# A change to a kernel

A Trainium2 kernel in Tile. Each change is traced through the code before it is run; then its result is given, and at the end why.

## The inputs

From the reference program:

~~~python
kernel_name = 'mk_gnn_resnorm_d4_gnn_r8_2c6a7d'
~~~

The reference program's inputs, by name, type and shape:

~~~text
x: float32 [12500, 32]
src: int32 [400000]
dst: int32 [400000]
edge_attr_2: float32 [400000, 2]
edge_attr_3: float32 [400000, 3]
edge_attr_5: float32 [400000, 5]
edge_weight: float32 [400000]
edge_weight1: float32 [400000, 1]
L0_gnn_W: float32 [6, 8, 8]
L1_gnn_weight: float32 [4, 4, 32, 32]
L2_gnn_g: float32 [32, 96]
L2_gnn_mu: float32 [3, 2]
L2_gnn_sigma: float32 [3, 2]
L2_gnn_root: float32 [32, 32]
L2_gnn_bias: float32 [32]
L3_gnn_w1: float32 [1, 64]
L3_gnn_b1: float32 [64]
L3_gnn_w2: float32 [64, 384]
L3_gnn_b2: float32 [384]
~~~

## The kernel

This version passes the check below. Parts that the changes do not touch are left out, as marked.

~~~python
import math
from contextlib import ExitStack, nullcontext
import concourse.bass as bass
import concourse.tile as tile
from concourse import mybir
from concourse.bass import ds
from concourse.masks import make_identity
from concourse._compat import with_exitstack
F32 = mybir.dt.float32
I32 = mybir.dt.int32
AF = mybir.ActivationFunctionType
ALU = mybir.AluOpType
AX = mybir.AxisListType
DVE = mybir.EngineType.DVE
SP = mybir.EngineType.SP
PSUM = bass.MemoryType.PSUM
DRAM = bass.MemoryType.DRAM
P = 128
F = 32
T = 5
G = 25
W = 64
B = 5
Q = 4
BN = 16
S3 = 3
LAG = 2
V = 16
EPS_LN = 1e-5
COMBOS = [(0, 0, 0), (0, 1, 1), (1, 0, 1), (1, 1, 0), (1, 1, 1), (2, 1, 1)]
def split(n):
    p = max(d for d in range(1, P + 1) if n % d == 0)
    return p, n // p
@with_exitstack
def kernel_body(
    ctx: ExitStack,
    tc: tile.TileContext,
    x_in: bass.AP,
    src_t: bass.AP,
    dst_t: bass.AP,
    src_n: bass.AP,
    dst_n: bass.AP,
    sh_t: bass.AP,
    ea2_t: bass.AP,
    ew_n: bass.AP,
    w0: bass.AP,
    w1: bass.AP,
    l2_g: bass.AP,
    l2_mu: bass.AP,
    l2_sigma: bass.AP,
    l2_root: bass.AP,
    l2_bias: bass.AP,
    l3_w1: bass.AP,
    l3_b1: bass.AP,
    l3_w2: bass.AP,
    l3_b2: bass.AP,
    cg_rows: bass.AP,
    cg_coef: bass.AP,
    out: bass.AP,
):
    nc = tc.nc
    N = x_in.shape[0]
    NG = src_t.shape[0]
    GT = G * T
    NS = NG * G
    SE = T * P
    PB, NB = split(N)
    PQ, RQ = split(NS)
    const = ctx.enter_context(tc.tile_pool(name="const", bufs=1))
    dram = ctx.enter_context(tc.tile_pool(name="dram", bufs=1, space=DRAM))
    ident = const.tile([P, P], F32, name="ident")
    make_identity(nc, ident)
    iota_s = const.tile([P, W], F32, name="iota_s")
    nc.gpsimd.iota(
        iota_s, pattern=[[1, W]], base=0, channel_multiplier=0, allow_small_or_imprecise_dtypes=True
    )
    psc = ctx.enter_context(tc.tile_pool(name="psc", bufs=1, space=PSUM))
    consts = psc.tile([P, W + P], F32, name="consts")
    iota_w, before_p = consts[:, 0:W], consts[:, W : W + P]
    nc.vector.tensor_copy(iota_w, iota_s)
    past = const.tile([P, 1], F32, name="past")
    nc.gpsimd.iota(
        past, pattern=[[0, 1]], base=N, channel_multiplier=1, allow_small_or_imprecise_dtypes=True
    )
    before = const.tile([P, P], F32, name="before")
# ... lines 86 to 96 left out
    eps_ln = const.tile([P, 1], F32, name="eps_ln")
    nc.vector.memset(eps_ln, EPS_LN)
    nodes = ctx.enter_context(tc.tile_pool(name="nodes", bufs=1))
    x_cur = nodes.tile([PB, NB, F], F32, name="x_cur")
    src_c = nodes.tile([P, GT], I32, name="src_c")
    rel_c = nodes.tile([P, G, T], F32, name="rel_c")
    base_c = nodes.tile([1, G], I32, name="base_c")
    def from_rows(queue, out, in_):
        p = PB // 16 * 16
        queue.dma_start(out[:p], in_[:p])
        if p < PB:
            queue.dma_start(out[p:], in_[p:])
    layer0 = ctx.enter_context(ExitStack())
    acc0 = layer0.enter_context(tc.tile_pool(name="acc0", bufs=1)).tile([124, 2, N + W], F32, name="acc0")
    nc.vector.memset(acc0, 0.0)
    xgs0 = layer0.enter_context(tc.tile_pool(name="xgs0", bufs=3))
    base_i = const.tile([1, NS], I32, name="base_i")
    src_all = const.tile([P, NG, GT], I32, name="src_all")
    rel_all = const.tile([P, NG, GT], F32, name="rel_all")
    wins_i = const.tile([1, NG], I32, name="wins_i")
    wide_i = const.tile([1, 1], I32, name="wide_i")
    nc.sync.dma_start(src_all, src_t.rearrange("n p g -> p n g"))
    with tc.tile_pool(name="pre", bufs=1) as pre:
        low_d = dram.tile([NS], F32, name="low_d")
        win_d = dram.tile([NS], I32, name="win_d")
        low = pre.tile([PQ, RQ], F32, name="low")
        low_i = pre.tile([PQ, RQ], I32, name="low_i")
        high_i = pre.tile([PQ, RQ], I32, name="high_i")
        dst_v = dst_n.rearrange("(q r e) -> q r e", r=RQ, e=SE)
        d_i = pre.tile([PQ, RQ, SE], I32, name="d_i")
        from_rows(nc.sync, d_i, dst_v)
        nc.vector.tensor_reduce(low_i, d_i, AX.X, ALU.min)
        nc.vector.tensor_reduce(high_i, d_i, AX.X, ALU.max)
        nc.vector.tensor_copy(low, low_i)
        span = pre.tile([PQ, RQ], I32, name="span")
        nc.vector.tensor_tensor(span, high_i, low_i, ALU.subtract)
        win = pre.tile([PQ, RQ], I32, name="win")
# ... lines 134 to 139 left out
        base_bc = pre.tile([P, NS], F32, name="base_bc")
        nc.sync.dma_start(base_bc, low_row.to_broadcast([P, NS]))
        nc.vector.tensor_copy(base_i, base_bc[0:1, :])
        dst_all = pre.tile([P, NG, GT], I32, name="dst_all")
# ... lines 144 to 150 left out
        win_row = pre.tile([1, NG, G], I32, name="win_row")
        nc.sync.dma_start(win_row, win_d.rearrange("(a n g) -> a n g", a=1, g=G))
        win_f = pre.tile([1, NG], F32, name="win_f")
        nc.vector.tensor_reduce(win_f, win_row, AX.X, ALU.max)
        nc.vector.tensor_scalar(wins_i, win_f, 1.0, None, op0=ALU.max)
        wide = pre.tile([1, 1], F32, name="wide")
        nc.vector.tensor_reduce(wide, win_f, AX.X, ALU.max)
        nc.vector.tensor_scalar(wide_i, wide, 1.0, None, op0=ALU.min)
    NT = NG * GT
    NM = N // 2
    rel_d = dram.tile([NT * P], F32, name="rel_d")
    pair_d = dram.tile([NT], I32, name="pair_d")
    mw_d = dram.tile([NT], F32, name="mw_d")
    most_d = dram.tile([NG], F32, name="most_d")
    over_i = const.tile([1, 1], I32, name="over_i")
    more_i = const.tile([1, NG], I32, name="more_i")
    nid = const.tile([P, 2], F32, name="nid")
    pid = const.tile([P, 1], I32, name="pid")
    nc.gpsimd.iota(pid, pattern=[[0, 1]], base=0, channel_multiplier=1)
    nc.vector.tensor_scalar(pid, pid, 4, None, op0=ALU.logical_shift_right)
    for h in range(2):
        nc.vector.tensor_scalar(nid[:, h : h + 1], pid, 2.0, float(h), op0=ALU.mult, op1=ALU.add)
    wc0 = const.tile([P, 2, F], F32, name="wc0")
    wc1 = const.tile([Q * F, 16, F], F32, name="wc1")
    root = const.tile([Q * F, Q * F], F32, name="root")
# ... lines 176 to 179 left out
    wc2 = const.tile([96, F], F32, name="wc2")
    for k in range(3):
        nc.sync.dma_start(wc2[k * F : (k + 1) * F, :], l2_g[:, k * F : (k + 1) * F])
    bias_bc = const.tile([P, F], F32, name="bias_bc")
    nc.sync.dma_start(bias_bc, l2_bias.rearrange("(a o) -> a o", a=1).to_broadcast([P, F]))
    mu_bc = const.tile([P, 6], F32, name="mu_bc")
# ... lines 186 to 188 left out
    isg_bc = const.tile([P, 6], F32, name="isg_bc")
# ... lines 190 to 193 left out
    nc.vector.tensor_tensor(isg_bc, isg_bc, isg_bc, ALU.mult)
    nc.vector.tensor_scalar(isg_bc, isg_bc, 1e-15, None, op0=ALU.add)
    nc.vector.reciprocal(isg_bc, isg_bc)
    hw = const.tile([P, 1], F32, name="hw")
    hb = const.tile([P, 1], F32, name="hb")
    for h0 in (0, 64):
        nc.sync.dma_start(hw[h0 : h0 + 64], l3_w1.rearrange("a h -> h a"))
        nc.sync.dma_start(hb[h0 : h0 + 64], l3_b1.rearrange("(h a) -> h a", a=1))
    wr = const.tile([P, 3, 8, 16], F32, name="wr")
    b2r = const.tile([P, 3, 8, 16], F32, name="b2r")
    wc3 = const.tile([80, F], F32, name="wc3")
    wc3s = const.tile([P, F], F32, name="wc3s")
    nc.vector.memset(wc3, 0.0)
    nc.vector.memset(wc3s, 0.0)
    for f in range(3):
        nc.sync.dma_start(wc3[24 * f : 24 + 24 * f, 8:F], ident[0:24, 0:24])
    nc.sync.dma_start(wc3[72:80, 0:8], ident[0:8, 0:8])
    nc.vector.tensor_reduce(
        wc3s[:, 0:8], ident.rearrange("p (u j) -> p u j", j=16), AX.X, ALU.add
    )
    cent = const.tile([P, 4], F32, name="cent")
    for k in range(4):
        nc.vector.memset(cent[:, k : k + 1], -1.0 + 2.0 * k / 3.0)
    with (
        tc.tile_pool(name="wpre", bufs=1) as wpre,
        tc.tile_pool(name="wps", bufs=2, space=PSUM) as wps,
    ):
        rows = wpre.tile([8, 248], F32, name="rows")
        nc.sync.dma_start(rows, cg_rows)
        coef = wpre.tile([P, 2, 6, 3], F32, name="coef")
        nc.sync.dma_start(coef, cg_coef.rearrange("c p i k -> p c i k"))
        wm = wpre.tile([8, 6, 8], F32, name="wm")
        nc.sync.dma_start(wm, w0.rearrange("i m o -> m i o"))
        nc.vector.memset(wc0, 0.0)
        for c, n in ((0, 124), (1, 124)):
            pw = wps.tile([P, 6, 8], F32, name="pw")
            nc.tensor.matmul(
                pw[:n].rearrange("p i o -> p (i o)"),
                rows[:, c * 124 : c * 124 + n],
                wm.rearrange("m i o -> m (i o)"),
                start=True,
                stop=True,
            )
            we = wpre.tile([P, 6, 8], F32, name="we")
            nc.vector.tensor_copy(we[:n], pw[:n])
            for idx, (_, _, lo) in enumerate(COMBOS):
                for k in range(3 if lo else 1):
                    to = wc0[:n, c, 8 + k : F : 3] if lo else wc0[:n, c, 0:8]
                    nc.vector.scalar_tensor_tensor(
                        to, we[:n, idx, :], coef[:n, c, idx, k : k + 1], to, op0=ALU.mult, op1=ALU.add
                    )
        w2s = wpre.tile([P, 384], F32, name="w2s")
        b2s = wpre.tile([P, 384], F32, name="b2s")
# ... lines 247 to 251 left out
        ca = 0.5 / math.sqrt(math.pi)
        c0 = ca / math.sqrt(3.0)
        c1 = 1.0 / math.sqrt(8.0 * math.pi)
        c2 = 1.0 / math.sqrt(24.0 * math.pi)
        tmp = wpre.tile([P, 8, 8], F32, name="tmp")
        for w, r in ((w2s, wr), (b2s, b2r)):
            r00 = w[:, 0:64].rearrange("h (u v) -> h u v", v=8)
            r01 = w[:, 64:128].rearrange("h (u v) -> h u v", v=8)
# ... lines 260 to 263 left out
            nc.vector.scalar_tensor_tensor(
                r[:, 0, :, 8:16], r11[:, 0], n1 * c0, tmp, op0=ALU.mult, op1=ALU.add
            )
            nc.vector.tensor_scalar(tmp, r11[:, 2], -n1 * c2, None, op0=ALU.mult)
            nc.vector.tensor_scalar(r[:, 1, :, 0:8], r11[:, 1], n1 * c1, None, op0=ALU.mult)
            nc.vector.scalar_tensor_tensor(
                r[:, 1, :, 8:16], r11[:, 0], n1 * c0, tmp, op0=ALU.mult, op1=ALU.add
            )
            nc.vector.tensor_scalar(r[:, 2, :, 0:8], r00, n0 * ca, None, op0=ALU.mult)
            nc.vector.tensor_scalar(r[:, 2, :, 8:16], r01, n0 * ca, None, op0=ALU.mult)
    from_rows(nc.sync, x_cur, x_in.rearrange("(p c) f -> p c f", c=NB))
    x_dram = [x_in, None] + [dram.tile([N, F], F32, name=f"x{i}") for i in (2, 3)]
    hot_d = dram.tile([NS, P, T, W], F32, name="hot_d")
    fr_d = dram.tile([NG, P, GT * 9], F32, name="fr_d")
    basis_d = dram.tile([NG, 16, GT, P], F32, name="basis_d")
    y_d = dram.tile([NM + 8, 16, 2 * F], F32, name="y_d")
    sums = [dram.tile([N + P, F], F32, name=f"sums{t}") for t in range(T)]
    ZC = max(d for d in range(1, 513) if (N + P) * F // P % d == 0)
    def edge_pass(layer, pools, acc, prepare, product, chunks, xg_psum=False):
        io, work, ps_agg, ps_x, xgs = pools
        nch = len(chunks)
        rows = chunks[0][1] - chunks[0][0]
        def begin(i):
            rel = rel_all[:, i, :].rearrange("p (g t) -> p g t", t=T)
            return src_all[:, i, :], rel, base_i[:, i * G : (i + 1) * G], prepare(i, True)
        batch = [None]
        def gathered(s, begun):
            if not xg_psum:
                xg = work.tile([P, T, F], F32, name="xg", bufs=6)
            else:
                if s % B == 0:
                    batch[0] = xgs.tile([P, B, T, F], F32, name="xg", bufs=3)
                xg = batch[0][:, s % B]
            src = begun[0]
            for t in range(T):
                nc.gpsimd.indirect_dma_start(
                    out=xg[:, t, :],
                    out_offset=None,
                    in_=x_dram[layer],
                    in_offset=bass.IndirectOffsetOnAxis(
                        ap=src[:, s * T + t : s * T + t + 1], axis=0
                    ),
                )
            return xg
        def one_hot(i, s, begun, first):
            hot = work.tile([P, T, W], F32, name="hot", bufs=8 if layer == 0 else 4)
            kept = hot_d[ds(i * G + s, 1)].rearrange("a p t w -> (a p) t w")
            if first and layer == 3:
                nc.sync.dma_start(hot, kept)
                return hot
            nc.vector.tensor_tensor(
                hot,
                iota_w[:, None, :].to_broadcast([P, T, W]),
                begun[1][:, s, :, None].to_broadcast([P, T, W]),
                ALU.is_equal,
            )
            if first and layer == 0:
                nc.sync.dma_start(kept, hot)
            return hot
        if layer == 3:
            agg3 = ps_agg.tile([P, 2, W], F32, name="agg3")
            nc.vector.memset(agg3, 0.0)
        def aggregate3(msg_big, hot):
            msg, big = msg_big
            by_tile = big.rearrange("p (t o) u j -> p t o (u j)", o=4)
            for t in range(S3):
                nc.tensor.matmul(
                    agg3[:, 1, :], by_tile[:, t, 3, :], hot[:, t, :], start=(t == 0), stop=(t == S3 - 1)
                )
            for k, t in enumerate([*range(S3, T), *range(S3)]):
                n = 72 if t < S3 else 80
                nc.tensor.matmul(
                    agg3[:n, 0, :],
                    msg[:, t, 24 : 24 + n],
                    hot[:, t, :],
                    start=(k == 0),
                    stop=(k == T - 1),
                    skip_group_check=True,
                )
            return agg3
        def aggregate(prod, hot):
            if layer == 3:
                return aggregate3(prod, hot)
            agg = ps_agg.tile([rows, nch, W], F32, name="agg")
            for c, (a, b) in enumerate(chunks):
                for t in range(T):
                    nc.tensor.matmul(
                        agg[:, c, :],
                        prod[:, t, a:b],
                        hot[:, t, :],
                        start=(t == 0),
                        stop=(t == T - 1),
                    )
            return agg
        def add_up(s, begun, agg, adds):
            with tc.issue_after(adds[-1].ins) if adds else nullcontext():
                at = nc.values_load(
                    begun[2][0:1, s : s + 1],
                    engines=[DVE],
                    min_val=0,
                    max_val=N,
                    skip_runtime_bounds_check_because="a target's index or N, by the min below",
                )
            cols = acc[:, :, ds(at, W)]
            adds.append(nc.vector.tensor_tensor(cols, cols, agg, ALU.add))
        def run(groups, first=True):
            adds, sums = [], []
            for i, s, begun in groups:
                xg = gathered(s, begun)
                if xg_psum:
                    xp = ps_x.tile([P, T, F], F32, name="xp")
                    nc.scalar.copy(xp, xg)
                    xg = xp
                hot = one_hot(i, s, begun, first)
                prod, made = product(begun[3], i, s, xg)
                sums.append((s, begun, aggregate(prod, hot)))
                if len(sums) > LAG:
                    add_up(*sums.pop(0), adds)
                    tc.add_manual_dep(
# ... lines 383 to 386 left out
                        ),
                        reason="order of VectorE's work",
                    )
            for sum_ in sums:
                add_up(*sum_, adds)
        def run_ahead(groups, first=True):
            front, radial, multiply, reduce = product
            groups = iter(groups)
            adds = []
            def begin_group(g):
                if g is None:
                    return None
                i, s, begun = g
                hot = one_hot(i, s, begun, first)
                st = front(begun[3], i, s, gathered(s, begun))
                return g, hot, st, radial(st)
            ahead = begin_group(next(groups, None))
            last = None
            while ahead:
                (i, s, begun), hot, st, pr = ahead
                big = multiply(st, pr)
                ahead = begin_group(next(groups, None))
                red = reduce(st, big)
                if last:
                    add_up(*last, adds)
                last = s, begun, aggregate(red, hot)
            add_up(*last, adds)
        if isinstance(product, tuple):
            run = run_ahead
        def turns():
            begun = begin(0)
            for i in range(NG):
                now = begun
                for s in range(G):
                    if s == G // 2 and i + 1 < NG:
                        begun = begin(i + 1)
                    yield i, s, now
        run(turns())
        wide = nc.values_load(
            wide_i[0:1, 0:1],
            min_val=0,
            max_val=1,
            skip_runtime_bounds_check_because="0 or 1, by the min above",
        )
        with tc.If(wide > 0):
# ... lines 432 to 451 left out
    def by_rows(ps, sb, cols, name):
        px = ps.tile([Q * F, P], F32, name=f"px_{name}")
        nc.tensor.transpose(
            px[:, :PB], cols.rearrange("p c f -> p (c f)"), ident[:PB, :PB]
        )
        xT = sb.tile([Q * F, P], F32, name=f"xT_{name}")
        nc.scalar.copy(xT[:, :PB], px[:, :PB])
        return xT
    def node_pass(layer, acc=None, weights=None, own=None, more=None, bufs=2):
        with (
            tc.tile_pool(name=f"np{layer}", bufs=1) as npool,
            tc.tile_pool(name=f"npb{layer}", bufs=bufs) as nbp,
            tc.tile_pool(name=f"nps{layer}", bufs=2, space=PSUM) as nps,
            tc.tile_pool(name=f"npz{layer}", bufs=1, space=PSUM) as npz,
        ):
            if layer == 2:
                cnt = npool.tile([PB, NB, 1], F32, name="cnt")
# ... lines 469 to 474 left out
            for b0 in range(0, NB, BN):
# ... lines 476 to 478 left out
                z = nbp.tile([PB, BN, F], F32, name="z")[:, :n, :]
                if layer == 1:
                    for t in range(T):
                        part = nbp.tile([PB, BN, F], F32, name="part", bufs=2 * T)[:, :n, :]
# ... lines 483 to 489 left out
                else:
                    pz = npz.tile([PB, BN // Q, P], F32, name="pz")
                    for q in range(n // Q):
                        ps = nps.tile([P, P], F32, name="ps")
# ... lines 494 to 503 left out
                        sT = nbp.tile([P, P], F32, name="sT")
# ... lines 505 to 514 left out
                m = nbp.tile([PB, BN, 1], F32, name="m")[:, :n, :]
# ... lines 516 to 519 left out
                v = nbp.tile([PB, BN, 1], F32, name="v")[:, :n, :]
# ... lines 521 to 529 left out
    def layer_pools(es, layer, agg_bufs=3, x_bufs=2, xgs=None):
        io = es.enter_context(tc.tile_pool(name=f"io{layer}", bufs=2))
        work = es.enter_context(tc.tile_pool(name=f"work{layer}", bufs=2))
        ps_agg = es.enter_context(tc.tile_pool(name=f"agg{layer}", bufs=agg_bufs, space=PSUM))
        ps_x = es.enter_context(tc.tile_pool(name=f"xp{layer}", bufs=x_bufs, space=PSUM)) if x_bufs else None
        return io, work, ps_agg, ps_x, xgs or work
    if True:
      with ExitStack() as es:
        pools = layer_pools(es, 0, agg_bufs=4, xgs=xgs0)
        io, work = pools[:2]
        ps_b = es.enter_context(tc.tile_pool(name="psb", bufs=1, space=PSUM))
        def basis_rows(i):
            u = io.tile([P, GT, 2], F32, name="u")
            nc.sync.dma_start(u, ea2_t[i])
            d = io.tile([P, GT * 2, 4], F32, name="d", bufs=1)
# ... lines 545 to 553 left out
            basis = io.tile([P, GT * 16], F32, name="basis", bufs=1)
# ... lines 555 to 561 left out
            for b0 in range(0, GT, 32):
                pb = ps_b.tile([P, 4, P], F32, name="pb")
                bs = work.tile([P, 4, P], F32, name="bs", bufs=2)
# ... lines 565 to 579 left out
        def windows(i):
            t_i = io.tile([GT, P], I32, name="t_i", bufs=1)
            nc.sync.dma_start(t_i, dst_n.rearrange("(n q e) -> n q e", q=GT, e=P)[i])
            pair = io.tile([GT, 1], I32, name="pair", bufs=1)
            even = io.tile([GT, 1], I32, name="even", bufs=1)
            top = io.tile([GT, 1], I32, name="top", bufs=1)
# ... lines 586 to 591 left out
            rel_p = io.tile([GT, P], F32, name="rel_p", bufs=1)
# ... lines 593 to 598 left out
            mw = io.tile([GT, 1], F32, name="mw", bufs=1)
            nc.vector.tensor_copy(mw, top)
            nc.sync.dma_start(mw_d[turn].rearrange("(q r) -> q r", r=1), mw)
        def zero_fill(i):
            zero = io.tile([P, ZC], F32, name="zero", bufs=1)
            nc.vector.memset(zero, 0.0)
            if i < T:
                row = sums[i].rearrange("n f -> (n f)").rearrange("(p r c) -> p r c", p=P, c=ZC)
                nc.sync.dma_start(row, zero[:, None, :].to_broadcast([P, row.shape[1], ZC]))
            elif i == T:
                past_y = y_d[NM : NM + 8].rearrange("m k f -> (m k) f")
                nc.sync.dma_start(past_y, zero[:, 0 : 2 * F])
        def prepare0(i, first):
            sh = io.tile([P, GT, 9], F32, name="sh")
            nc.sync.dma_start(sh, sh_t[i])
            if first:
                basis_rows(i)
                windows(i)
                if 1 <= i <= T + 1:
                    zero_fill(i - 1)
            return sh
        def product0(sh, i, s, xg):
            prod = work.tile([P, T, 248], F32, name="prod")
# ... lines 622 to 636 left out
      with (
          tc.tile_pool(name="yio", bufs=4) as yio,
          tc.tile_pool(name="ypx", bufs=1, space=PSUM) as ypx,
          tc.tile_pool(name="ypy", bufs=3, space=PSUM) as ypy,
      ):
          def table(b0, b1):
              for c0 in range(b0, b1, Q):
                  xT = by_rows(ypx, yio, x_cur[:, c0 : c0 + Q, :], "y")
                  ys = yio.tile([PB, Q // 2, 16, 2, F], F32, name="ys")
                  for c in range(Q):
                      y = ypy.tile([PB, 16, F], F32, name="y")
# ... lines 648 to 666 left out
    def sums_of(es, layer, rows, side, pieces=1):
        pool = es.enter_context(tc.tile_pool(name=f"acc{layer}", bufs=1, side=side))
        return pool.tile([rows, pieces, N + W], F32, name=f"acc{layer}")
    layer2 = ctx.enter_context(ExitStack())
    acc2 = sums_of(layer2, 2, 97, "right")
    with ExitStack() as es:
        io = es.enter_context(tc.tile_pool(name="io1", bufs=2))
        one = es.enter_context(tc.tile_pool(name="one1", bufs=1))
        work = es.enter_context(tc.tile_pool(name="work1", bufs=2))
        ps_e = es.enter_context(tc.tile_pool(name="pse", bufs=2, space=PSUM))
        ps_m = es.enter_context(tc.tile_pool(name="psm", bufs=2, space=PSUM))
        ps_s = es.enter_context(tc.tile_pool(name="pss", bufs=1, space=PSUM))
        ps_r = es.enter_context(tc.tile_pool(name="psr1", bufs=1, space=PSUM))
        def load_pairs(i, to):
            nc.sync.dma_start(to, pair_d[ds(i * GT, GT)].rearrange("(a t) -> a t", a=1))
        def after(ins, other):
            tc.add_manual_dep(
                ins.ins,
                other.ins.name,
                mybir.DependencyInfo(mybir.DependencyClass.Sync, mybir.DependencyReason.DATA),
                reason="one wait for what several would be waited for",
            )
        src_2 = ps_s.tile([P, 2, G, T], F32, name="src_2")
        def turn1(i, pairs, ids, first=False):
# ... lines 691 to 694 left out
            spare = io.tile([P, G, T], F32, name="spare")
# ... lines 696 to 698 left out
            def head(s):
                bas = work.tile([P, T, P], F32, name="bas", bufs=3)
# ... lines 701 to 706 left out
                rel = work.tile([P, T, P], F32, name="rel", bufs=3)
                nc.sync.dma_start(rel.rearrange("p t e -> p (t e)"), spread(rel_d, s))
                rel_p = ps_r.tile([P, T, P], F32, name="rel_p")
                nc.scalar.copy(rel_p, rel)
                return bas, rel_p
            def spread(of, s):
                e0 = i * (G * SE) + s * SE
                return of[ds(e0, SE)].rearrange("(a e) -> a e", a=1).to_broadcast([P, SE])
            ahead = head(0)
            for s in range(G):
                if s % B == 0:
                    adds = work.tile([P, B, T, F], F32, name="adds", bufs=3)
                    tos = work.tile([P, B, T], I32, name="tos", bufs=3)
# ... lines 720 to 722 left out
                bm = work.tile([P, 2, T, P], F32, name="bm")
# ... lines 724 to 729 left out
                yw = work.tile([P, T, 2 * F], F32, name="yw", bufs=4)
# ... lines 731 to 741 left out
                pe = ps_e.tile([P, T, F], F32, name="pe")
# ... lines 743 to 751 left out
                msg = work.tile([P, T, F], F32, name="msg", bufs=3)
                nc.scalar.copy(msg, pe)
                row = work.tile([P, T, P], I32, name="row", bufs=3)
                nc.sync.dma_start(row.rearrange("p t e -> p (t e)"), spread(src_n, s))
                same = work.tile([P, T, P], F32, name="same", bufs=3)
# ... lines 757 to 759 left out
                dup = work.tile([P, T, P], F32, name="dup")
# ... lines 761 to 763 left out
                later = work.tile([P, T], F32, name="later")
                nc.vector.tensor_reduce(later, dup, AX.X, ALU.max)
                to_f = work.tile([P, T], F32, name="to_f")
                nc.vector.tensor_tensor(to_f, later, spare[:, s, :], ALU.mult)
                to_i = nc.vector.tensor_tensor(to, to_f, src_f[:, s, :], ALU.add)
                pm = ps_m.tile([P, T, F], F32, name="pm")
# ... lines 770 to 786 left out
        for i in range(NG):
            pairs = io.tile([1, GT], I32, name="pairs")
            load_pairs(i, pairs)
            turn1(i, pairs, nid, first=i == 0)
            if i == 1:
                mw = one.tile([NG, GT], F32, name="mw")
                nc.sync.dma_start(mw, mw_d.rearrange("(n g) -> n g", g=GT))
                most = one.tile([NG, 1], F32, name="most")
                nc.vector.tensor_reduce(most, mw, AX.X, ALU.max)
                nc.sync.dma_start(most_d.rearrange("(n a) -> n a", a=1), most)
                more = one.tile([1, NG], F32, name="more")
                nc.sync.dma_start(more, most_d.rearrange("(a n) -> a n", a=1))
                over_f = one.tile([1, 1], F32, name="over_f")
# ... lines 800 to 810 left out
        pairs_c = one.tile([1, GT], I32, name="pairs_c")
        nid_c = one.tile([P, 2], F32, name="nid_c")
        with tc.If(over > 0):
            with tc.For_i(0, NG, 1) as i:
# ... lines 815 to 822 left out
                with tc.For_i(0, n_more, 1):
                    nc.vector.tensor_scalar(
                        pairs_c, pairs_c, float(V // 2), float(NM), op0=ALU.add, op1=ALU.min
                    )
                    nc.vector.tensor_scalar(nid_c, nid_c, float(V), None, op0=ALU.add)
                    turn1(i, pairs_c, nid_c)
    node_pass(1)
    with ExitStack() as sums_es:
      own = sums_es.enter_context(tc.tile_pool(name="own", bufs=1)).tile([PB, NB, F], F32, name="own")
      with ExitStack() as es:
        pools = layer_pools(es, 2)
        io, work = pools[:2]
        one = es.enter_context(tc.tile_pool(name="one2", bufs=1))
        prods = [one.tile([P, T, 97], F32, name=f"prod{i}") for i in range(3)]
        for prod in prods:
            nc.vector.memset(prod[:, :, 96:97], 1.0)
        with tc.tile_pool(name="ownp", bufs=1, space=PSUM) as ownp:
            for c0 in range(0, NB, Q):
                xT = by_rows(ownp, io, x_cur[:, c0 : c0 + Q, :], "own")
                pr = ownp.tile([PB, Q, F], F32, name="pr")
                nc.tensor.matmul(
                    pr.rearrange("p c f -> p (c f)"), xT[:, :PB], root, start=True, stop=True
                )
                to = own[:, c0 : c0 + Q, :]
                nc.vector.tensor_tensor(to, x_cur[:, c0 : c0 + Q, :], pr, ALU.add)
                nc.vector.tensor_tensor(
                    to, to, bias_bc[:PB, None, :].to_broadcast([PB, Q, F]), ALU.add
                )
        def prepare2(i, first):
            u = io.tile([P, GT, 2], F32, name="u")
            nc.sync.dma_start(u, ea2_t[i])
            d = io.tile([P, GT, 3, 2], F32, name="d")
# ... lines 855 to 867 left out
            gauss = io.tile([P, GT, 3], F32, name="gauss")
            nc.vector.tensor_reduce(gauss, d, AX.X, ALU.add)
            nc.scalar.activation(gauss, gauss, AF.Exp, scale=-0.5)
            if first:
                frames(i)
            return gauss
        def frames(i):
            sh = io.tile([P, GT, 9], F32, name="sh", bufs=1)
            nc.sync.dma_start(sh, sh_t[i])
            rv = sh[:, :, 1:4]
            sq = io.tile([P, GT, 3], F32, name="sq", bufs=1)
            nc.vector.tensor_tensor(sq, rv, rv, ALU.mult)
            nr = io.tile([P, GT, 1], F32, name="nr", bufs=1)
            nc.vector.tensor_reduce(nr, sq, AX.X, ALU.add)
            nc.scalar.activation(nr, nr, AF.Sqrt)
            nc.vector.reciprocal(nr, nr)
            fr = io.tile([P, GT, 3, 3], F32, name="fr", bufs=1)
            q, e2, e1 = (fr[:, :, k, :] for k in range(3))
            nc.vector.tensor_tensor(q[:, :, 0:2], rv[:, :, 1:3], nr.to_broadcast([P, GT, 2]), ALU.mult)
            nc.vector.tensor_tensor(q[:, :, 2:3], rv[:, :, 0:1], nr, ALU.mult)
            ns = io.tile([P, GT, 1], F32, name="ns", bufs=1)
            nc.vector.tensor_scalar(ns, q[:, :, 2:3], 0.0, -2.0, op0=ALU.is_ge, op1=ALU.mult)
            nc.vector.tensor_scalar(ns, ns, 1.0, None, op0=ALU.add)
            g = io.tile([P, GT, 1], F32, name="g", bufs=1)
            nc.vector.tensor_tensor(g, q[:, :, 2:3], ns, ALU.subtract)
            nc.vector.reciprocal(g, g)
            m = io.tile([P, GT, 3], F32, name="m", bufs=1)
# ... lines 895 to 899 left out
            nc.vector.tensor_tensor(e1[:, :, 0:2], m[:, :, 0:2], ns.to_broadcast([P, GT, 2]), ALU.mult)
            nc.vector.tensor_scalar(e1[:, :, 0:1], e1[:, :, 0:1], 1.0, None, op0=ALU.add)
            nc.vector.tensor_tensor(e1[:, :, 2:3], q[:, :, 0:1], ns, ALU.mult)
            nc.vector.tensor_scalar(e2[:, :, 0:1], m[:, :, 1:2], -1.0, None, op0=ALU.mult)
# ... lines 904 to 907 left out
            nc.sync.dma_start(
                fr_d[ds(i, 1)].rearrange("a p (e k) -> (a p) e k", k=9), fr.rearrange("p e f i -> p e (f i)")
            )
        def product2(gauss, i, s, xg):
            prod = prods[s % 3]
            made = nc.vector.tensor_tensor(
                prod[:, :, 0:96].rearrange("p t (k f) -> p t k f", f=F),
                gauss[:, s * T : (s + 1) * T, :, None].to_broadcast([P, T, 3, F]),
                xg[:, :, None, :].to_broadcast([P, T, 3, F]),
                ALU.mult,
            )
            return prod, made
        edge_pass(2, pools, acc2, prepare2, product2, [(0, 97)], xg_psum=True)
      node_pass(2, acc2, [wc2], own=own)
    layer2.close()
    with ExitStack() as sums_es:
      acc3 = sums_of(sums_es, 3, P, "left", 2)
      with ExitStack() as es:
        pools = layer_pools(es, 3, agg_bufs=1, x_bufs=0)
        nc.vector.memset(acc3[:, 0, :], 0.0)
        nc.gpsimd.memset(acc3[:, 1, :], 0.0)
        io, work = pools[:2]
        ps_r = es.enter_context(tc.tile_pool(name="psr", bufs=3, space=PSUM))
        batches = [(t, min(t + 2, T)) for t in range(0, T, 2)]
        R3 = 3 * 128
        one = es.enter_context(tc.tile_pool(name="one3", bufs=1))
        dists = [one.tile([P, 3, P], F32, name=f"dist{i}") for i in range(4)]
        for d in dists:
            nc.vector.memset(d, 0.0)
        for _ in range(3):
            pr = ps_r.tile([P, 2, 512], F32, name="pr")
            for k in range(2):
                nc.tensor.matmul(
                    pr[:, k, :R3],
                    ident[0:64, :],
                    wr[0:64].rearrange("h o u j -> h (o u j)"),
                    start=True,
                    stop=True,
                )
        fas = []
        def by_kind(pr):
            return bass.AP(
                pr.tensor,
                pr.offset,
                [list(pr.ap[0]), list(pr.ap[1]), [128, 2], [128, 2], [16, 8], [1, 16]],
            )
        def prepare3(i, first):
            if not first:
                fas.clear()
            fr = io.tile([P, GT, 3, 3], F32, name="fr")
            nc.sync.dma_start(
                fr.rearrange("p e f i -> p e (f i)"), fr_d[ds(i, 1)].rearrange("a p (e k) -> (a p) e k", k=9)
            )
            return fr
        def front3(fr, i, s, xg):
            dist = dists[s % 2]
            ew = ew_n[ds(i * (G * SE) + s * SE, SE)].rearrange("(a t e) -> a t e", a=1, e=P)
            for k in range(2):
                some = ew[:, k::2, :]
                nc.sync.dma_start(
                    dist[64 * k : 64 * k + 64, : some.shape[1], :],
                    some.to_broadcast([64, some.shape[1], P]),
                )
            h = work.tile([P, 3, P], F32, name="h", bufs=4)
            h_i = nc.scalar.activation(h, dist, AF.Relu, bias=hb, scale=hw)
            if len(fas) > 1:
                tc.add_manual_dep(
                    h_i.ins,
                    fas[-2].ins.name,
                    mybir.DependencyInfo(mybir.DependencyClass.NoSync, mybir.DependencyReason.SCHED_ONLY),
                    reason="order of ScalarE's work",
                )
            frs = fr[:, s * T : (s + 1) * T]
            v = xg[:, :, 8:F].rearrange("p t (v i) -> p t v i", i=3)
            tv = work.tile([P, T, 3, 8, 3], F32, name="tv")
            nc.vector.tensor_tensor(
                tv,
                v[:, :, None].to_broadcast([P, T, 3, 8, 3]),
                frs[:, :, :, None, :].to_broadcast([P, T, 3, 8, 3]),
                ALU.mult,
            )
            fa = work.tile([P, T, 4, 16], F32, name="fa", bufs=3)
            nc.vector.tensor_reduce(fa[:, :, 0:3, 8:16], tv, AX.X, ALU.add)
            nc.scalar.copy(
                fa[:, :, 0:4:3, 0:8], xg[:, :, None, 0:8].to_broadcast([P, T, 2, 8])
            )
            nc.scalar.copy(fa[:, :, 3, 8:16], fa[:, :, 0, 8:16])
            nc.scalar.copy(fa[:, :, 1, 0:8], fa[:, :, 2, 8:16])
            fas.append(nc.scalar.mul(fa[:, :, 2, 0:8], fa[:, :, 1, 8:16], -1.0))
            return h, frs, fa
        def radial3(st):
            h = st[0]
            prs = []
            for a, b in batches:
                pr = ps_r.tile([P, 2, 512], F32, name="pr")
                nc.scalar.copy(
                    pr[:, : b - a, :R3],
                    b2r.rearrange("p o u j -> p (o u j)")[:, None, :].to_broadcast([P, b - a, R3]),
                )
                for k in range(b - a):
                    nc.tensor.matmul(
                        pr[:, k, :R3],
                        h[64 * k : 64 * k + 64, a // 2, :],
                        wr[64 * k : 64 * k + 64].rearrange("h o u j -> h (o u j)"),
                        start=False,
                        stop=True,
                        skip_group_check=True,
                    )
                prs.append(pr)
            return prs
        def multiply3(st, prs):
            fa = st[2].rearrange("p t o j -> p (t o) j")
            big = work.tile([P, T * 4, 8, 16], F32, name="big")
            for (a, b), pr in zip(batches, prs):
                n = b - a
                nc.vector.tensor_tensor(
                    big[:, a * 4 : b * 4].rearrange("p (t a b) u j -> p t a b u j", a=2, b=2),
                    by_kind(pr[:, :n, :]),
                    fa[:, a * 4 : b * 4, None, :]
                    .to_broadcast([P, n * 4, 8, 16])
                    .rearrange("p (t a b) u j -> p t a b u j", a=2, b=2),
                    ALU.mult,
                )
            return big
        def reduce3(st, big):
            frs = st[1]
            msg = work.tile([P, T, 104], F32, name="msg")
            kinds = big.rearrange("p (t o) u j -> p t (o u) j", o=4)
            nc.vector.tensor_reduce(msg[:, :, 0:24], kinds[:, :, 0:24], AX.X, ALU.add)
            nc.vector.tensor_reduce(msg[:, S3:, 96:104], kinds[:, S3:, 24:32], AX.X, ALU.add)
            nc.vector.tensor_tensor(
                msg[:, :, 24:96].rearrange("p t (o u i) -> p t o u i", o=3, i=3),
                msg[:, :, 0:24].rearrange("p t (o u) -> p t o u", u=8)[:, :, :, :, None]
                .to_broadcast([P, T, 3, 8, 3]),
                frs[:, :, :, None, :].to_broadcast([P, T, 3, 8, 3]),
                ALU.mult,
            )
            return msg, big
        edge_pass(3, pools, acc3, prepare3, (front3, radial3, multiply3, reduce3), [(24, 104)])
      node_pass(3, acc3, [wc3, wc3s])
def _cg_coeff(j1, m1, j2, m2, j3, m3):
    if m3 != m1 + m2:
        return 0.0
    f = math.factorial
    vmin = max(0, j2 - j3 - m1, j1 + m2 - j3)
    vmax = min(j1 + j2 - j3, j1 - m1, j2 + m2)
    pref = (2 * j3 + 1) * f(j3 + j1 - j2) * f(j3 - j1 + j2) * f(j1 + j2 - j3) / f(j1 + j2 + j3 + 1)
    pref *= f(j3 + m3) * f(j3 - m3) * f(j1 - m1) * f(j1 + m1) * f(j2 - m2) * f(j2 + m2)
# ... lines 1056 to 1064 left out
    def qmat(l):
        q = np.zeros((2 * l + 1, 2 * l + 1), dtype=np.complex128)
        for m in range(-l, 0):
            q[l + m, l + abs(m)] = 1 / np.sqrt(2)
            q[l + m, l - abs(m)] = -1j / np.sqrt(2)
        q[l, l] = 1.0
        for m in range(1, l + 1):
            q[l + m, l + abs(m)] = (-1) ** m / np.sqrt(2)
            q[l + m, l - abs(m)] = 1j * (-1) ** m / np.sqrt(2)
        return (-1j) ** l * q
# ... lines 1075 to 1081 left out
def _layer0_tables():
# ... lines 1083 to 1085 left out
    for r in range(248):
        a, f = (r // F, r % F) if r < 128 else (4 + (r - 128) // 24, 8 + (r - 128) % 24)
        le, i = (0, 0) if a == 0 else (1, a - 1) if a < 4 else (2, a - 4)
        ln, m, j = (0, f, 0) if f < 8 else (1, (f - 8) // 3, (f - 8) % 3)
        rows[m, r] = 1.0
        for idx, (e, n, lo) in enumerate(COMBOS):
            if (e, n) == (le, ln):
                coef[r // 124, r % 124, idx, : 2 * lo + 1] = _so3_cg(e, n, lo)[i, j]
    return rows, coef
def kernel(**inputs):
# ... lines 1096 to 1098 left out
    a = {k: np.asarray(v) for k, v in inputs.items()}
    n_nodes, n_edges = a["x"].shape[0], a["src"].shape[0]
    turns = n_edges // (G * T * P)
    def by_tile(v):
        v = v.reshape(turns, G * T, P, *v.shape[1:])
        return np.ascontiguousarray(np.swapaxes(v, 1, 2))
    rows, coef = _layer0_tables()
    arrays = {
        "x_in": a["x"],
        "src_t": by_tile(a["src"]),
        "dst_t": by_tile(a["dst"]),
        "src_n": a["src"],
        "dst_n": a["dst"],
        "sh_t": by_tile(
            np.concatenate([a["edge_weight1"], a["edge_attr_3"], a["edge_attr_5"]], axis=1)
        ),
        "ea2_t": by_tile(a["edge_attr_2"]),
        "ew_n": a["edge_weight"],
        "w0": a["L0_gnn_W"],
# ... lines 1118 to 1130 left out
    arrays = {f"in_{k}": np.ascontiguousarray(v) for k, v in arrays.items()}
    nc = bacc.Bacc("TRN2", target_bir_lowering=False, num_devices=1)
    args = [
        nc.dram_tensor(k, v.shape, mybir.dt.from_np(v.dtype), kind="ExternalInput").ap()
        for k, v in arrays.items()
    ]
    args.append(nc.dram_tensor("out_0", (n_nodes, F), F32, kind="ExternalOutput").ap())
# ... lines 1138 to 1142 left out
~~~

## The check

Each version is built for the chip and then run in the instruction-level simulator with its race detector on. The run must end, and the outputs must be finite and agree with the reference within bounds. A version can fail by a data race, a semaphore race, a deadlock, NaN or inf, wrong values, a read of memory that it has not written, or a refusal by the build. The simulator fills memory that was never written with NaN and refuses most reads of bytes that still belong to an earlier tile. Tile gives a tile its slot at its first write; tiles of one tag take their slots in the order in which the code first writes them, while other ready work may be reordered; a deadlock over slots is found when the kernel is built.

## Change 1, to the kernel above

~~~diff
--- before.py
+++ after.py
@@ -23,7 +23,6 @@
 B = 5
 Q = 4
 BN = 16
-S3 = 3
 LAG = 2
 V = 16
 EPS_LN = 1e-5
@@ -75,7 +74,7 @@
         iota_s, pattern=[[1, W]], base=0, channel_multiplier=0, allow_small_or_imprecise_dtypes=True
     )
     psc = ctx.enter_context(tc.tile_pool(name="psc", bufs=1, space=PSUM))
-    consts = psc.tile([P, W + P], F32, name="consts")
+    consts = psc.tile([P, 512], F32, name="consts")
     iota_w, before_p = consts[:, 0:W], consts[:, W : W + P]
     nc.vector.tensor_copy(iota_w, iota_s)
     past = const.tile([P, 1], F32, name="past")
@@ -201,13 +200,12 @@
         nc.sync.dma_start(hb[h0 : h0 + 64], l3_b1.rearrange("(h a) -> h a", a=1))
     wr = const.tile([P, 3, 8, 16], F32, name="wr")
     b2r = const.tile([P, 3, 8, 16], F32, name="b2r")
-    wc3 = const.tile([80, F], F32, name="wc3")
+    wc3 = const.tile([72, F], F32, name="wc3")
     wc3s = const.tile([P, F], F32, name="wc3s")
     nc.vector.memset(wc3, 0.0)
     nc.vector.memset(wc3s, 0.0)
     for f in range(3):
         nc.sync.dma_start(wc3[24 * f : 24 + 24 * f, 8:F], ident[0:24, 0:24])
-    nc.sync.dma_start(wc3[72:80, 0:8], ident[0:8, 0:8])
     nc.vector.tensor_reduce(
         wc3s[:, 0:8], ident.rearrange("p (u j) -> p u j", j=16), AX.X, ALU.add
     )
@@ -321,24 +319,21 @@
                 nc.sync.dma_start(kept, hot)
             return hot
         if layer == 3:
-            agg3 = ps_agg.tile([P, 2, W], F32, name="agg3")
-            nc.vector.memset(agg3, 0.0)
+            agg3s = ps_agg.tile([P, 2, 2, W], F32, name="agg3")
+            nc.vector.memset(agg3s, 0.0)
+            turn3 = [0]
         def aggregate3(msg_big, hot):
             msg, big = msg_big
+            agg3 = agg3s[:, turn3[0] % 2]
+            turn3[0] += 1
             by_tile = big.rearrange("p (t o) u j -> p t o (u j)", o=4)
-            for t in range(S3):
+            for t in range(T):
                 nc.tensor.matmul(
-                    agg3[:, 1, :], by_tile[:, t, 3, :], hot[:, t, :], start=(t == 0), stop=(t == S3 - 1)
-                )
-            for k, t in enumerate([*range(S3, T), *range(S3)]):
-                n = 72 if t < S3 else 80
+                    agg3[:, 1, :], by_tile[:, t, 3, :], hot[:, t, :], start=(t == 0), stop=(t == T - 1)
+                )
+            for t in range(T):
                 nc.tensor.matmul(
-                    agg3[:n, 0, :],
-                    msg[:, t, 24 : 24 + n],
-                    hot[:, t, :],
-                    start=(k == 0),
-                    stop=(k == T - 1),
-                    skip_group_check=True,
+                    agg3[:72, 0, :], msg[:, t, 24:96], hot[:, t, :], start=(t == 0), stop=(t == T - 1)
                 )
             return agg3
         def aggregate(prod, hot):
@@ -927,30 +922,30 @@
         nc.vector.memset(acc3[:, 0, :], 0.0)
         nc.gpsimd.memset(acc3[:, 1, :], 0.0)
         io, work = pools[:2]
-        ps_r = es.enter_context(tc.tile_pool(name="psr", bufs=3, space=PSUM))
-        batches = [(t, min(t + 2, T)) for t in range(0, T, 2)]
+        ps_r = es.enter_context(tc.tile_pool(name="psr", bufs=2, space=PSUM))
+        batches = [(0, 3), (3, T)]
         R3 = 3 * 128
         one = es.enter_context(tc.tile_pool(name="one3", bufs=1))
         dists = [one.tile([P, 3, P], F32, name=f"dist{i}") for i in range(4)]
         for d in dists:
             nc.vector.memset(d, 0.0)
-        for _ in range(3):
-            pr = ps_r.tile([P, 2, 512], F32, name="pr")
-            for k in range(2):
+        for _ in range(2):
+            pr = ps_r.tile([P, 3, 512], F32, name="pr")
+            for k in range(3):
                 nc.tensor.matmul(
-                    pr[:, k, :R3],
+                    pr[:, k, :].rearrange("p (a c) -> p a c", a=4),
                     ident[0:64, :],
-                    wr[0:64].rearrange("h o u j -> h (o u j)"),
+                    wr[0:64, 0:1].rearrange("h o u j -> h o (u j)").to_broadcast([64, 4, P]),
                     start=True,
                     stop=True,
                 )
         fas = []
-        def by_kind(pr):
-            return bass.AP(
-                pr.tensor,
-                pr.offset,
-                [list(pr.ap[0]), list(pr.ap[1]), [128, 2], [128, 2], [16, 8], [1, 16]],
-            )
+        frames3 = [0]
+        def step_of(a):
+            return 512 if a == 0 else 2 * 512 - R3 // 2
+        def tiles_of(pr, a, b, dims):
+            return bass.AP(pr.tensor, pr.offset, [list(pr.ap[0]), [step_of(a), b - a], *dims])
+        by_kind = [[128, 2], [128, 2], [16, 8], [1, 16]]
         def prepare3(i, first):
             if not first:
                 fas.clear()
@@ -963,11 +958,13 @@
             dist = dists[s % 2]
             ew = ew_n[ds(i * (G * SE) + s * SE, SE)].rearrange("(a t e) -> a t e", a=1, e=P)
             for k in range(2):
-                some = ew[:, k::2, :]
-                nc.sync.dma_start(
-                    dist[64 * k : 64 * k + 64, : some.shape[1], :],
-                    some.to_broadcast([64, some.shape[1], P]),
-                )
+                some = ew[:, 0::2, :]
+                if k == 0:
+                    nc.sync.dma_start(dist[0:64], some.to_broadcast([64, 3, P]))
+                    continue
+                some = ew[:, 1:4:2, :]
+                nc.sync.dma_start(dist[64:P, 0:2, :], some.to_broadcast([64, 2, P]))
+                nc.sync.dma_start(dist[64:P, 2:3, :], ew[:, 4:5, :].to_broadcast([64, 1, P]))
             h = work.tile([P, 3, P], F32, name="h", bufs=4)
             h_i = nc.scalar.activation(h, dist, AF.Relu, bias=hb, scale=hw)
             if len(fas) > 1:
@@ -977,7 +974,12 @@
                     mybir.DependencyInfo(mybir.DependencyClass.NoSync, mybir.DependencyReason.SCHED_ONLY),
                     reason="order of ScalarE's work",
                 )
-            frs = fr[:, s * T : (s + 1) * T]
+            f0 = W + P + frames3[0] % 4 * T * 9
+            frames3[0] += 1
+            nc.scalar.copy(
+                consts[:, f0 : f0 + T * 9], fr[:, s * T : (s + 1) * T].rearrange("p t f i -> p (t f i)")
+            )
+            frs = consts[:, f0 : f0 + T * 9].rearrange("p (t f i) -> p t f i", f=3, i=3)
             v = xg[:, :, 8:F].rearrange("p t (v i) -> p t v i", i=3)
             tv = work.tile([P, T, 3, 8, 3], F32, name="tv")
             nc.vector.tensor_tensor(
@@ -999,20 +1001,24 @@
             h = st[0]
             prs = []
             for a, b in batches:
-                pr = ps_r.tile([P, 2, 512], F32, name="pr")
+                pr = ps_r.tile([P, 3, 512], F32, name="pr")
                 nc.scalar.copy(
-                    pr[:, : b - a, :R3],
+                    tiles_of(pr, a, b, [[1, R3]]),
                     b2r.rearrange("p o u j -> p (o u j)")[:, None, :].to_broadcast([P, b - a, R3]),
                 )
-                for k in range(b - a):
-                    nc.tensor.matmul(
-                        pr[:, k, :R3],
-                        h[64 * k : 64 * k + 64, a // 2, :],
-                        wr[64 * k : 64 * k + 64].rearrange("h o u j -> h (o u j)"),
-                        start=False,
-                        stop=True,
-                        skip_group_check=True,
-                    )
+                flat = pr.rearrange("p k c -> p (k c)")
+                for t in range(a, b):
+                    pieces = [(t % 2, 0, R3)] if t < T - 1 else [(0, 0, R3 // 2), (1, R3 // 2, R3)]
+                    for k, c0, c1 in pieces:
+                        at = (t - a) * step_of(a)
+                        nc.tensor.matmul(
+                            flat[:, at + c0 : at + c1],
+                            h[64 * k : 64 * k + 64, t // 2, :],
+                            wr[64 * k : 64 * k + 64].rearrange("h o u j -> h (o u j)")[:, c0:c1],
+                            start=False,
+                            stop=True,
+                            skip_group_check=True,
+                        )
                 prs.append(pr)
             return prs
         def multiply3(st, prs):
@@ -1022,7 +1028,7 @@
                 n = b - a
                 nc.vector.tensor_tensor(
                     big[:, a * 4 : b * 4].rearrange("p (t a b) u j -> p t a b u j", a=2, b=2),
-                    by_kind(pr[:, :n, :]),
+                    tiles_of(pr, a, b, by_kind),
                     fa[:, a * 4 : b * 4, None, :]
                     .to_broadcast([P, n * 4, 8, 16])
                     .rearrange("p (t a b) u j -> p t a b u j", a=2, b=2),
@@ -1031,10 +1037,9 @@
             return big
         def reduce3(st, big):
             frs = st[1]
-            msg = work.tile([P, T, 104], F32, name="msg")
+            msg = work.tile([P, T, 96], F32, name="msg")
             kinds = big.rearrange("p (t o) u j -> p t (o u) j", o=4)
             nc.vector.tensor_reduce(msg[:, :, 0:24], kinds[:, :, 0:24], AX.X, ALU.add)
-            nc.vector.tensor_reduce(msg[:, S3:, 96:104], kinds[:, S3:, 24:32], AX.X, ALU.add)
             nc.vector.tensor_tensor(
                 msg[:, :, 24:96].rearrange("p t (o u i) -> p t o u i", o=3, i=3),
                 msg[:, :, 0:24].rearrange("p t (o u) -> p t o u", u=8)[:, :, :, :, None]
~~~

### Trace

1. The hunks, in the diff's order.
 - `S3` is deleted.
 - `consts` grows from 192 to 512 columns of fp32, in PSUM.
 - `wc3` shrinks to 72 rows and loses the DMA for rows 72:80.
 - `agg3` becomes `agg3s` `[P, 2, 2, W]` with a Python counter `turn3`. `aggregate3` runs T matmuls into piece 1 and T into `[:72, 0, :]`, without `skip_group_check`.
 - `ps_r` goes to 2 slots of `[P, 3, 512]`, `batches` becomes `[(0, 3), (3, T)]`, and two warm-up tiles cover all columns.
 - `frames3`, `step_of`, `tiles_of` and `by_kind` are new.
 - `front3` loads tile 4 into both partition halves of `dist`, and copies the frames into `consts`.
 - `radial3` and `multiply3` use the new addresses, and tile 4 is split in two.
 - `msg` shrinks to 96 columns and one reduce goes.

2. PSUM space. `consts` takes 512*4 = 2048 bytes, one bank, and its earlier 768 bytes were padded to one bank as well, so other layers do not change. In layer 3: `psc` 1 bank, `agg3s` 2*2*64*4 = 1024 bytes padded to 1, `ps_r` 2 slots of 3*2048 bytes = 6. The sum is 8 of 8 banks. `x_bufs=0` adds none, and `node_pass(3, ...)` opens its pools after the inner `es` closes. It fits exactly.

3. The deleted name. The printed users of `S3` were the two loops of `aggregate3` and the second reduce in `reduce3`; all are rewritten. No printed line still names it.

4. Does the arithmetic still cover scalar outputs? Formerly tiles 0..2 went through `big` and `wc3s`, tiles 3..4 through `msg[96:104]` and `wc3` rows 72:80. Now `for t in range(T)` sends kind 3 of all five tiles to piece 1. `wc3s[:, 0:8]` sums the 16 j of each u, since column p = 16u+j of `big` becomes partition p of piece 1. Rows 24f to 24f+24 of `wc3` for f = 0, 1, 2 end at 72, matching `msg[:, t, 24:96]`. The column counts agree. How `node_pass` slices by weight is left out; the call passes `wc3` with its shape.

5. Accumulation bits in `agg3s`. Both halves share one bank, and `start=True` clears the bits of that bank. Could one group's start fall inside another group? The piece-1 group runs t = 0..4 with stop at 4, then the 72-row group does the same. TensorE pairs on one bank keep queue order under Tile, so no two groups are open together. The Trainium skill's PSUM page says the clear touches bits, not data, so half 0 survives while half 1 is written.

6. Rows 72..127 of piece 0 are read by `cols = acc[:, :, ds(at, W)]` plus `agg`, shape `[P, 2, W]`. Matmuls never write those rows. `nc.vector.memset(agg3s, 0.0)` writes both halves over 128 partitions, and bits set on rows 72..95 leave data alone. The rows stay zero.

7. Turn order. Frame 0: aggregate to half 0. Frame 1: `add_up(*last, adds)` reads half 0, then aggregate writes half 1. Frame 12 of group 0 uses half 0; frame 24 half 0; group 1 frame 0 half 1. In a dynamic second pass 25 is odd, so two neighbouring turns may meet one half. Within one iteration the matmul's write after the add's read is within one tile and thus ordered, along with the bank tracking across engines; between iterations the default `For_i` back edge is a full barrier.

8. Warm-up of the bits. `pr[:, k, :]` viewed as `[P, 4, 128]` is 512 columns, one bank. The moving operand is `wr[0:64, 0:1]` made `[64, 1, 128]`, broadcast to `[64, 4, 128]`; stationary is `ident[0:64, :]`, M = 128. Shapes agree and K = 64 on both. Two tiles of three banks cover the two slots, with every column's bit set, which matters because tile 4 uses columns the first batch never touches. No later matmul there has start, so bits stay set and `start=False` adds onto the ScalarE bias.

9. Addresses in `radial3`. Batch (0, 3): starts 0, 512, 1024, each 384 wide, in banks 0, 1, 2. Batch (3, 5): step 1024-192 = 832. Tile 3 fills 0:384 in bank 0. Tile 4 fills 832:1216; its pieces are `(0, 0, 192)` to 832:1024, the end of bank 1, and `(1, 192, 384)` to 1024:1216, bank 2. No matmul crosses a bank. The ScalarE copy of the bias through `tiles_of(pr, a, b, [[1, R3]])` writes the same columns, and the only accesses crossing a boundary are ScalarE's write and VectorE's read, contiguous in a partition; the Trainium skill's advanced page allows one instruction to read several banks.

10. Do different row tiles meet in a bank? First batch: k = 0, 1, 0 on banks 0, 1, 2. Second: tile 3 with k = 1 on bank 0, tile 4 with k = 0 on bank 1 and k = 1 on bank 2. Each bank has one row tile per use, and uses are separated by a VectorE read and a ScalarE write.

11. Inputs of those matmuls. `dist[0:64]` takes `ew[:, 0::2, :]`, tiles 0, 2, 4. `dist[64:P, 0:2]` takes `1:4:2`, tiles 1, 3; `dist[64:P, 2:3]` takes tile 4. Index t//2 gives 0,0,1,1,2, so h[64:128, 2] holds tile 4 as the split needs. `hw` and `hb` fill both halves. `wr`'s upper rows come from left-out lines 247 to 251; the code before the change already multiplied tiles 1 and 3 with them.

12. `multiply3` reads at offsets up to 2*512+128+128+127 = 1407, or 832+383 = 1215, under 1536. Kinds are 0, 1, 1, 2 for o = 0..3, unchanged. One operand is PSUM, `fa` is SBUF. `tiles_of` reads `.tensor`, `.offset` and `.ap` from `pr` itself rather than from a slice; other lines call `.rearrange` and `.to_broadcast` on whole tiles, so a tile acts as an access pattern, though these attributes on one are not shown.

13. Slot order of `pr`. Frame 0 writes two tiles; `multiply(st, pr)` reads both before `begin_group` writes frame 1's two. The code order has each read ahead of the write that needs its slot, so no cycle arises.

14. Frames in `consts`. f0 is 192, 237, 282, 327; the last ends at 372, under 512. ScalarE writes 45 fp32 before `tv` and `reduce3` read them. Frame 4 rewrites frame 0's slot after reduce(0), which comes before front(4) in code. The `tv` product pairs SBUF `xg` (no `xg_psum` in layer 3) with PSUM `frs`; the `msg` product pairs SBUF with PSUM. Each stays within the VectorE limit of one PSUM tensor. ScalarE writes and VectorE reads in this bank, `iota_w` included, are one tile, so the bank tracking orders them. All new edges point backward in code, and the `fas[-2]` edge does too.

15. `msg` columns 0:24 and 24:96 are both written before `msg[:, t, 24:96]` is read; nothing reads 96:104 any more.

16. No fault was found. The riskiest new access is tile 4's split over banks 1 and 2 with `start=False`. It closes on `pieces`, whose cut falls at 1024, and on the warm-up over all 512 columns of each bank. The residue is the attribute use on a whole tile and the unseen `node_pass`. The forecast is that the version passes.

Verdict before the run: it passes the check (chance of passing: 83 in 100).

### Result

The version passed the check. It also gave the right result on a Trainium2 chip.

## Why change 1 passed

A near version failed with a data race:

~~~text
PsumBankConflict: PSUM bank conflict (core 0): PE WRITE(pr_99269) and the earlier PE WRITE(pr_99269) both use PSUM bank 6, partitions 0-31, and nothing orders them: the earlier instruction is PE instruction #19688 and engine PE is only synchronized with PE instructions through #19683. PSUM collision: two Tensor Engine matmuls from different row tiles (stationary operands at SBUF partitions 0 and 64, tiling mode 64x128) write the same PSUM bank quadrant (partitions 0-127 and 0-127) without ordering. The PE array runs different row tiles of one tiling mode concurrently; on trn2 this is NRT error 1004 (PSUM_COLLISION) at 4 or more fp32 columns per matmul and silently wrong sums at 1-2 columns.
[cut]
~~~

From that version to this one (the hunks that bear on the fault; one other is left out):

~~~diff
--- before.py
+++ after.py
@@ -934,17 +934,17 @@
             for k in range(3):
                 nc.tensor.matmul(
-                    pr[:, k, :R3],
+                    pr[:, k, :].rearrange("p (a c) -> p a c", a=4),
                     ident[0:64, :],
-                    wr[0:64].rearrange("h o u j -> h (o u j)"),
+                    wr[0:64, 0:1].rearrange("h o u j -> h o (u j)").to_broadcast([64, 4, P]),
                     start=True,
                     stop=True,
                 )
         fas = []
-        def by_kind(pr):
-            return bass.AP(
-                pr.tensor,
-                pr.offset,
-                [list(pr.ap[0]), list(pr.ap[1]), [128, 2], [128, 2], [16, 8], [1, 16]],
-            )
+        frames3 = [0]
+        def step_of(a):
+            return 512 if a == 0 else 2 * 512 - R3 // 2
+        def tiles_of(pr, a, b, dims):
+            return bass.AP(pr.tensor, pr.offset, [list(pr.ap[0]), [step_of(a), b - a], *dims])
+        by_kind = [[128, 2], [128, 2], [16, 8], [1, 16]]
         def prepare3(i, first):
             if not first:
@@ -1003,12 +1004,14 @@
                 pr = ps_r.tile([P, 3, 512], F32, name="pr")
                 nc.scalar.copy(
-                    pr[:, : b - a, :R3],
+                    tiles_of(pr, a, b, [[1, R3]]),
                     b2r.rearrange("p o u j -> p (o u j)")[:, None, :].to_broadcast([P, b - a, R3]),
                 )
+                flat = pr.rearrange("p k c -> p (k c)")
                 for t in range(a, b):
                     pieces = [(t % 2, 0, R3)] if t < T - 1 else [(0, 0, R3 // 2), (1, R3 // 2, R3)]
                     for k, c0, c1 in pieces:
+                        at = (t - a) * step_of(a)
                         nc.tensor.matmul(
-                            pr[:, t - a, c0:c1],
+                            flat[:, at + c0 : at + c1],
                             h[64 * k : 64 * k + 64, t // 2, :],
                             wr[64 * k : 64 * k + 64].rearrange("h o u j -> h (o u j)")[:, c0:c1],
@@ -1026,5 +1029,5 @@
                 nc.vector.tensor_tensor(
                     big[:, a * 4 : b * 4].rearrange("p (t a b) u j -> p t a b u j", a=2, b=2),
-                    by_kind(pr[:, :n, :]),
+                    tiles_of(pr, a, b, by_kind),
                     fa[:, a * 4 : b * 4, None, :]
                     .to_broadcast([P, n * 4, 8, 16])
~~~

It holds because no PSUM bank takes matmuls from two row tiles during one use of `pr`. The easiest break is tile 4, whose output columns are split: `pieces` gives columns 0:192 to k = 0 (operands at partition 0) and 192:384 to k = 1 (partition 64).

`step_of(3)` is 2 * 512 - 192 = 832. The first piece therefore writes 832:1024, the end of the tile's second bank, and the second writes 1024:1216, in its third bank. Tile 3 stays in the first bank with k = 1.

The near version wrote `pr[:, t - a, c0:c1]`, which put both pieces in `pr[:, 1, ...]`, one bank. Its message names two PE writes to one `pr` tile, in bank 6, with stationary operands at partitions 0 and 64. It does not name the source line, but tile 4's pair is the only one in one use of `pr` that mixes k in a bank, and the repair moves that pair to two banks.

The rule comes from the message and the PSUM page: different row tiles may not write one bank at the same time. Disjoint columns do not help, and queue order does not order them.

`tiles_of` gives the bias copy and the multiply the same step, and the warm-up over all 512 columns sets the bits that tile 4's new columns need.

The trace in hindsight. Step 10 decided it, on the addresses counted in step 9: banks 0, 1 and 2 each take one row tile per use. One phrase in step 10 is false: "uses are separated by a VectorE read and a ScalarE write". Between the warm-up matmuls and the first frame's matmuls only the ScalarE bias copy stands; no VectorE read of `pr` is printed there. The conclusion survives, since that copy writes the banks in between. Step 1 also lists `by_kind` as new, though the name stood before as a function and is now a list; nothing rested on it.

The result settles the doubt about `.tensor`, `.offset` and `.ap` on a whole tile, the 8 of 8 banks, and `node_pass` with 72 rows of `wc3`. Steps 4 and 11 leaned on left-out lines. The second pass of step 7 hangs on the runtime condition `wide > 0`; whether the run took it is not shown.

To carry over. When one matmul is split into pieces whose operands start at different partitions (0 and 64 here), compute the PSUM bank of each piece's output: disjoint columns of one bank are not enough, and the copy and the read must follow the same addresses.
